# Retimed emission schedule for the last three batch groups, with a PE transpose of the attention scores and a bn_stats-based final layer norm in the tail

A Trainium2 kernel in Tile, reviewed for correctness before it was run.

## The reference

~~~python
import numpy as np
import jax
import jax.numpy as jnp
def _softmax(x, axis=-1):
    return jax.nn.softmax(x, axis=axis)
def _gelu(x):
    return jax.nn.gelu(x, approximate=True)
def _silu(x):
    return jax.nn.silu(x)
def _sigmoid(x):
    return jax.nn.sigmoid(x)
def _layernorm(x, axis=-1, eps=1e-5):
    m = jnp.mean(x, axis=axis, keepdims=True)
    v = jnp.var(x, axis=axis, keepdims=True)
    return (x - m) / jnp.sqrt(v + eps)
def _scatter_add(tgt, idx, src, axis=0):
    return tgt.at[idx].add(src)
def _segment_sum(src, seg, n):
    return jax.ops.segment_sum(src, seg, n)
kernel_name = 'mk_adj_resnorm_d4_adj_512_889e3e'
def setup_inputs(seed: int = 0):
    np.random.seed(seed)
    _w = jnp.asarray
    def _rec_inputs():
        import jax
        import jax.numpy as jnp
        _gk = jax.random.key(seed)
        x = -0.0003929 + 0.9999 * jax.random.normal(jax.random.fold_in(_gk, 1), (128, 128, 512), jnp.float32)
        _w = (1.0 + jnp.arange(128, dtype=jnp.float32)) ** -0.5
        _w = _w / _w.mean()
        _pij = jnp.clip(0.03125 * _w[:, None] * _w[None, :], 0.0, 1.0)
        _a = jax.random.uniform(jax.random.fold_in(_gk, 2), (128, 128)) < _pij
        _a = jnp.logical_or(_a, jnp.eye(128, dtype=bool))
        _af = _a.astype(jnp.float32)
        _af = _af * jax.random.uniform(jax.random.fold_in(_gk, 3), (128, 128), jnp.float32, 0.05, 1)
        adj = _af
        return x, adj
    x, adj = _rec_inputs()
    def _L0_gnn_setup():
        import jax, jax.numpy as jnp
        import numpy as np
        B, N, D, O = (8, 4096, 512, 512)
        key = jax.random.key(seed)
        k1, k2, k3, k4 = jax.random.split(key, 4)
        x = jax.random.normal(k1, (B, N, D), dtype=jnp.float32)
        adj = jax.random.uniform(k2, (N, N), dtype=jnp.float32)
        weight = jax.random.normal(k3, (D, O), dtype=jnp.float32) * 0.02
        bias = jax.random.normal(k4, (O,), dtype=jnp.float32) * 0.02
        return {'x': x, 'adj': adj, 'weight': weight, 'bias': bias}
    _L0_gnn_all = _L0_gnn_setup()
    _L0_gnn_in = {k: v for k, v in _L0_gnn_all.items() if k in ('weight', 'bias', )}
    del _L0_gnn_all
    def _L1_gnn_setup():
        import jax, jax.numpy as jnp
        import numpy as np
        B, N, D = (8, 2048, 512)
        key = jax.random.key(seed)
        k1, k2, k3, k4, k5 = jax.random.split(key, 5)
        neuron_states = jax.random.normal(k1, (B, N, D), dtype=jnp.float32)
        adjacency = jax.random.randint(k2, (N, N), 0, 2).astype(jnp.float32)
        scale = 1.0 / np.sqrt(D)
        Wq = jax.random.normal(k3, (D, D), dtype=jnp.float32) * scale
        Wk = jax.random.normal(k4, (D, D), dtype=jnp.float32) * scale
        Wv = jax.random.normal(k5, (D, D), dtype=jnp.float32) * scale
        return {'neuron_states': neuron_states, 'adjacency': adjacency, 'Wq': Wq, 'Wk': Wk, 'Wv': Wv}
    _L1_gnn_all = _L1_gnn_setup()
    _L1_gnn_in = {k: v for k, v in _L1_gnn_all.items() if k in ('Wq', 'Wk', 'Wv', )}
    del _L1_gnn_all
    def _L2_gnn_setup():
        import jax, jax.numpy as jnp
        import numpy as np
        ALPHA = 0.2
        key = jax.random.key(seed)
        k0, k1, k2, k3 = jax.random.split(key, 4)
        B, N, C, F = (64, 1024, 512, 512)
        x = jax.random.normal(k0, (B, N, C), dtype=jnp.float32)
        W = jax.random.normal(k1, (C, F), dtype=jnp.float32) * (1.414 / np.sqrt(C + F))
        a = jax.random.normal(k2, (2 * F, 1), dtype=jnp.float32) * (1.414 / np.sqrt(2 * F + 1))
        beta = jnp.ones((1,), dtype=jnp.float32)
        mask = (jax.random.uniform(k3, (N, N)) < 0.3).astype(jnp.float32)
        return {'x': x, 'W': W, 'a': a, 'beta': beta, 'mask': mask}
    _L2_gnn_all = _L2_gnn_setup()
    _L2_gnn_in = {k: v for k, v in _L2_gnn_all.items() if k in ('W', 'a', 'beta', )}
    del _L2_gnn_all
    def _L3_gnn_setup():
        import jax, jax.numpy as jnp
        import numpy as np
        key = jax.random.key(seed)
        k1, k2, k3, k4 = jax.random.split(key, 4)
        B, D, N = (4, 128, 512)
        scale = 1.0 / np.sqrt(2 * D)
        x = jax.random.normal(k1, (B, D, N), dtype=jnp.float32)
        W1 = jax.random.normal(k2, (D, D), dtype=jnp.float32) * scale
        W2 = jax.random.normal(k3, (D, D), dtype=jnp.float32) * scale
        b = jax.random.normal(k4, (D,), dtype=jnp.float32) * scale
        return {'x': x, 'W1': W1, 'W2': W2, 'b': b}
    _L3_gnn_all = _L3_gnn_setup()
    _L3_gnn_in = {k: v for k, v in _L3_gnn_all.items() if k in ('b', )}
    del _L3_gnn_all
    return {
        "x": x,
        "adj": adj,
        "L0_gnn_weight": _L0_gnn_in["weight"],
        "L0_gnn_bias": _L0_gnn_in["bias"],
        "L1_gnn_Wq": _L1_gnn_in["Wq"],
        "L1_gnn_Wk": _L1_gnn_in["Wk"],
        "L1_gnn_Wv": _L1_gnn_in["Wv"],
        "L2_gnn_W": _L2_gnn_in["W"],
        "L2_gnn_a": _L2_gnn_in["a"],
        "L2_gnn_beta": _L2_gnn_in["beta"],
        "L3_gnn_b": _L3_gnn_in["b"],
    }
def reference(x, adj, L0_gnn_weight, L0_gnn_bias, L1_gnn_Wq, L1_gnn_Wk, L1_gnn_Wv, L2_gnn_W, L2_gnn_a, L2_gnn_beta, L3_gnn_b):
    import jax
    import jax.numpy as jnp
    def _L0_gnn_ref(x, adj, weight, bias):
        import jax, jax.numpy as jnp
        import numpy as np
        B, N, D, O = (8, 4096, 512, 512)
        y = jnp.einsum('nm,bmd->bnd', adj, x)
        out = jnp.einsum('bnd,do->bno', y, weight) + bias
        return out
    def _L1_gnn_ref(neuron_states, adjacency, Wq, Wk, Wv):
        import jax, jax.numpy as jnp
        import numpy as np
        B, N, D = (8, 2048, 512)
        q = jnp.einsum('bnd,ed->bne', neuron_states, Wq)
        k = jnp.einsum('bnd,ed->bne', neuron_states, Wk)
        v = jnp.einsum('bnd,ed->bne', neuron_states, Wv)
        rel = jnp.einsum('bnd,bmd->bnm', q, k)
        rel = adjacency.T[None, :, :] * rel
        rel = rel / jnp.linalg.norm(rel, axis=2, keepdims=True)
        return jnp.einsum('bnm,bmd->bnd', rel, v)
    def _L2_gnn_ref(x, W, a, beta, mask):
        import jax, jax.numpy as jnp
        import numpy as np
        ALPHA = 0.2
        F_ = W.shape[1]
        h = jnp.einsum('bnc,cf->bnf', x, W)
        a1, a2 = (a[:F_, 0], a[F_:, 0])
        s1 = jnp.einsum('bnf,f->bn', h, a1)
        s2 = jnp.einsum('bnf,f->bn', h, a2)
        e = jax.nn.leaky_relu(s1[:, :, None] + s2[:, None, :], negative_slope=ALPHA)
        e = e * mask[None, :, :]
        att = jax.nn.softmax(e, axis=2)
        h_prime = jnp.einsum('bij,bjf->bif', att, h)
        return jax.nn.elu(h_prime + beta * h)
    def _L3_gnn_ref(x, W1, W2, b):
        import jax, jax.numpy as jnp
        import numpy as np
        A = jnp.einsum('od,bdn->bon', W1, x)
        C = jnp.einsum('od,bdn->bon', W2, x) + b[None, :, None]
        pre = A[:, :, None, :] + (C - A)[:, :, :, None]
        out = jnp.max(jax.nn.relu(pre), axis=-1)
        return out
    x = _layernorm(x + _L0_gnn_ref(x, adj, L0_gnn_weight, L0_gnn_bias), axis=-1)
    x = _layernorm(x + _L1_gnn_ref(x, adj, L1_gnn_Wq, L1_gnn_Wk, L1_gnn_Wv), axis=-1)
    x = _layernorm(x + _L2_gnn_ref(x, L2_gnn_W, L2_gnn_a, L2_gnn_beta, adj), axis=-1)
    x = _layernorm(x + _L3_gnn_ref(x, adj, adj, L3_gnn_b), axis=-1)
    return x
~~~

## The kernel before

This version passed the check below.

~~~python
from contextlib import ExitStack
import concourse.bass as bass
import concourse.tile as tile
from concourse import mybir
from concourse.masks import make_identity
from concourse._compat import with_exitstack
FP = mybir.dt.float32
AF = mybir.ActivationFunctionType
ALU = mybir.AluOpType
AX = mybir.AxisListType
EPS = 1e-5
ALPHA = 0.2
class InOrder:
    def __init__(self, tc, engine):
        self.tc, self.engine = tc, engine
    def __getattr__(self, name):
        op = getattr(self.engine, name)
        return lambda *args, **kw: self.tc.keep_in_program_order(op(*args, **kw))
@with_exitstack
def kernel_body(
    ctx: ExitStack,
    tc: tile.TileContext,
    x: bass.AP,
    adj: bass.AP,
    w0: bass.AP,
    bias0: bass.AP,
    wq: bass.AP,
    wk: bass.AP,
    wv: bass.AP,
    w2: bass.AP,
    a2: bass.AP,
    beta: bass.AP,
    b3: bass.AP,
    out: bass.AP,
):
    nc = tc.nc
    pe, dve, act, pool = (InOrder(tc, e) for e in (nc.tensor, nc.vector, nc.scalar, nc.gpsimd))
    sync = InOrder(tc, nc.sync)
    B, N, D = x.shape
    P = 128
    assert N == P and D % P == 0
    K = D // P
    Q = P // 32
    H = D // 2
    G = 4
    NG = B // G
    WARM = 8
    assert B % G == 0 and K == 4
    const = ctx.enter_context(tc.tile_pool(name="const", bufs=1))
    data = ctx.enter_context(tc.tile_pool(name="data", bufs=2))
    work = ctx.enter_context(tc.tile_pool(name="work", bufs=1))
    small = ctx.enter_context(tc.tile_pool(name="small", bufs=4))
    psum = ctx.enter_context(tc.tile_pool(name="psum", bufs=1, space=bass.MemoryType.PSUM))
    dram = ctx.enter_context(tc.tile_pool(name="dram", bufs=2, space=bass.MemoryType.DRAM))
    def bank(name):
        return psum.tile([P, D], FP, tag="ps", name=name, bufs=3)
    def on_all(row, n):
        return bass.AP(tensor=row.tensor, offset=row.offset, ap=[[0, P], [1, n]])
    adj_sb = const.tile([P, P], FP)
    nc.sync.dma_start(adj_sb, adj)
    x1, x2, x3 = {}, {}, {}
    def load(g):
        x1[g] = data.tile([P, G, D], FP, tag="x1", name=f"x1_{g}", bufs=3)
        if g == 0:
            for b in range(G):
                nc.sync.dma_start(x1[g][:, b, :], x[b])
                if b == 1:
                    nc.sync.dma_start(bias_sb, on_all(bias0, D))
        else:
            sync.dma_start(x1[g], x[g * G : (g + 1) * G].rearrange("b n d -> n b d"))
    bias_sb = const.tile([P, D], FP)
    load(0)
    w0_sb = const.tile([P, K, D], FP)
    nc.scalar.dma_start(w0_sb, w0.rearrange("(k p) f -> p k f", p=P))
    wq_sb = work.tile([P, K, D], FP, tag="tv", name="wq_sb")
    nc.sync.dma_start(wq_sb, wq.rearrange("(k p) f -> p k f", p=P))
    wk_sb = work.tile([P, K, D], FP, tag="c", name="wk_sb")
    nc.sync.dma_start(wk_sb, wk.rearrange("(k p) f -> p k f", p=P))
    wv_sb = work.tile([P, K, D], FP, tag="xB", name="wv_sb")
    nc.sync.dma_start(wv_sb, wv.rearrange("(k p) f -> p k f", p=P))
    w2_sb = const.tile([P, K, D], FP)
    nc.sync.dma_start(w2_sb, w2.rearrange("(k p) f -> p k f", p=P))
    a_sb = data.tile([P, 2, D], FP, tag="x3", name="a_sb")
    nc.sync.dma_start(a_sb.rearrange("p s d -> p (s d)"), on_all(a2, 2 * D))
    beta_sb = const.tile([P, 1], FP)
    nc.sync.dma_start(beta_sb, on_all(beta, 1))
    b3_sb = const.tile([P, 1], FP)
    nc.sync.dma_start(b3_sb, b3.rearrange("(p o) -> p o", o=1))
    bias_halves = {0: bias_sb[:, :H], 2: bias_sb[:, H:]}
    ident = const.tile([P, P], FP)
    make_identity(nc, ident)
    for tag, n in (("r0", 2), ("r12", 1)):
        for i in range(n):
            r = psum.tile([P, 2, H], FP, tag=tag, name=f"first_{tag}_{i}", bufs=n)
            pe.matmul(r, ident, ident[:, None, :].to_broadcast([P, G, P]), start=True, stop=True)
    mhalf = const.tile([P, G], FP)
    dve.memset(mhalf, -0.5)
    adjT = const.tile([P, P], FP)
    pt = bank("p_adjT")
    pe.transpose(pt[:, :P], adj_sb, ident)
    dve.tensor_copy(adjT, pt[:, :P])
    warm = bank("p_warm")
    for i in range(WARM):
        pe.matmul(warm[:, :P], ident, ident, start=True, stop=True)
    adj_b = adj_sb[:, None, :].to_broadcast([P, G, P])
    adjT_b = adjT[:, None, :].to_broadcast([P, G, P])
    m_qk = const.tile([P, K, D], FP)
    wvT = const.tile([P, K, D], FP)
    wa = psum.tile([P, 2, D], FP, tag="wa", name="wa")
    wa_sum = const.tile([P, 2], FP)
    beta_i = const.tile([P, P], FP)
    beta_b = beta_i[:, None, :].to_broadcast([P, G, P])
    def weight_blocks(at, key, w, keep=0, tag=None):
        def blk(kh, ch):
            return w[:, 2 * kh : 2 * kh + 2, H * ch : H * ch + H]
        t = {}
        def factor(i):
            if i == 0:
                home, args = (const, {}) if tag is None else (data, dict(tag=tag))
                u = home.tile([P, 3 + keep, 2, H], FP, name=f"t_{key}", **args)
                t.update({2: u[:, 0], 3: u[:, 1], 4: u[:, 2]})
                t[1] = u[:, 3] if keep else blk(0, 1)
                bw[key] = {
                    1: blk(0, 0), 2: blk(1, 0), 3: blk(1, 1), 4: t[4], 5: t[1], 6: t[2], 7: t[3],
                }
            to, left, op, right = (
                (3, blk(1, 1), ALU.subtract, blk(0, 1)),
                (2, t[3], ALU.add, blk(0, 0)),
                (4, blk(1, 0), ALU.subtract, t[2]),
                (1, blk(0, 1), ALU.subtract, blk(0, 0)),
            )[i]
            dve.tensor_tensor(t[to], left, right, op)
        for i in range(4):
            emit(at[i], factor, i)
    bw = {}
    def prepare_v(c):
        pv = bank(f"p_wv{c}")
        for e in range(K):
            pe.transpose(pv[:, e * P : (e + 1) * P], wv_sb[:, e, c * P : (c + 1) * P], ident)
        act.copy(wvT[:, c, :], pv)
    col = const.tile([P, 2, K], FP)
    def prepare_dots(k):
        for i in range(2):
            scr = work.tile([P, D], FP, tag="scr", name=f"scr_wa_{i}_{k}", bufs=2)
            dve.scalar_tensor_tensor(
                scr,
                w2_sb[:, k, :],
                1.0,
                a_sb[:, i, :],
                op0=ALU.mult,
                op1=ALU.mult,
                accum_out=col[:, i, k : k + 1],
            )
    def prepare_rows():
        for i in range(2):
            for k in range(K):
                pe.transpose(
                    wa[:, i, k * P : (k + 1) * P],
                    col[:, i, k : k + 1].to_broadcast([P, P]),
                    ident,
                )
    pieces = []
    def emit(at, f, *args):
        pieces.append((at, lambda: f(*args)))
    def each(at, f):
        for b in range(len(at)):
            emit(at[b], f, b)
    def row(at, step, n=G):
        return [at + i * step for i in range(n)]
    TABLE = dict(
        load=[-20], y=row(0.5, 1), y_sums=row(4.3, 0.5), y_w=row(7, 1, 7),
        stats0=row(14.4, 0.4), norm0=[16.2], apply0=row(16.8, 0.33),
        turn=row(21.4, 1), turn_blocks=row(18.4, 0.6),
        move=row(20.5, 0.1), x_sums=row(25.3, 0.5), m=row(28, 1, 7), scores=row(36.5, 1),
        masked=[39.95], squares=[40.4], turn_rel=[40.3],
        move_rel=row(41.2, 0.1), inverse=[42.5], v=row(42, 1, 7), attend=row(50.6, 1),
        residual=row(51.0, 1), dots=[51.7, 53.8, 54.9, 55.6], norm1=[54.6], scale=[57.2],
        apply1=row(65.4, 0.33),
        spread=[57.3], leaky=[62.6], weighted=[62.9], greatest=[63.9], exps=[64.0],
        divide=[65.2], turn_att=[68.6], with_beta=[69.0], turn_blocks_2=[65.7], move_2=[65.8], gather=row(71.5, 1),
        z_sums=row(75.3, 0.5), z_w=row(77, 1, 7), exp=[86.0, 87.0, 96.0, 99.6],
        elu=[86.4, 87.4, 96.8, 100.3], norm2=[101.4], apply2=row(102.4, 0.33),
        widen=[104.2, 104.9, 105.6, 106.3], top=[104.7, 105.4, 106.1, 106.8],
        norm3=[107.4], apply3=row(108.4, 0.33), store=[109.8],
    )
    FIRST = {
        0: dict(stats0=row(15.8, 0.02), norm0=[15.95], apply0=row(18.0, 0.1), turn=row(20.4, 0.3),
                dots=row(57.8, 0.1), scale=[58.9], spread=[61.6]),
        1: dict(y=row(-9.5, 0.3), y_sums=row(-4.0, 0.1), apply0=row(18.0, 0.1), turn=row(20.3, 0.3),
                x_sums=row(22.5, 0.5)),
    }
    LAST = {
        NG - 3: dict(
            exp=[0.8, 1.5, 2.2, 11.0], elu=[9.7, 12.3, 14.6, 17.2], norm2=[19.5],
            apply2=row(21.0, 0.8), widen=[24.5, 27.1, 29.7, 32.3], top=[25.5, 28.0, 30.6, 33.2],
            stats3=[27.0, 29.9, 32.2, 35.8], norm3=[42.0], apply3=row(44.0, 0.8), store=[47.4],
        ),
        NG - 2: dict(
            scale=[5.6], apply1=row(24.3, 0.8), spread=[6.9], leaky=[7.4], weighted=[9.0],
            greatest=[10.5], exps=[11.2], divide=[13.6], turn_att=[18.3], with_beta=[18.9],
            gather=row(36.7, 0.9), z_sums=row(39.95, 1.3),
            z_w=[40.0, 41.8, 43.5, 45.2, 47.0, 49.4, 51.1], exp=[51.5, 52.2, 56.2, 58.6],
            elu=row(56.9, 2.3), norm2=[66.1], apply2=row(67.7, 0.8), widen=row(73.0, 0.86),
            top=[73.7, 74.6, 78.0, 78.9], stats3=row(79.8, 0.9), norm3=[83.4],
            apply3=row(84.8, 0.8), store=[88.2],
        ),
        NG - 1: dict(
            m=[0.0, 1.73, 3.46, 5.2, 7.4, 9.1, 10.8], scores=row(12.7, 0.9), masked=[16.4],
            squares=[17.2], turn_rel=[17.1], move_rel=row(18.0, 0.1), inverse=[20.0], v=[16.7, 18.4, 21.0, 22.7, 25.3, 27.9, 30.5],
            attend=row(33.2, 0.86), residual=row(34.1, 1.65), norm1=[40.65], dots=row(40.7, 1.53),
            scale=[47.0], apply1=row(47.5, 0.8), spread=[48.9], leaky=[49.4], weighted=[51.0],
            greatest=[52.4], exps=row(53.2, 0.6), divide=row(53.9, 0.6),
            turn_att=row(54.4, 0.6), with_beta=row(54.9, 0.6), gather=[55.2, 56.1, 60.5, 65.0],
            z_w=[57.0, 61.5, 66.0, 69.5], exp=[60.6, 65.0, 69.6, 73.2],
            elu=[66.3, 68.8, 71.3, 75.5], norm2=[68.5, 71.0, 73.5, 77.7],
            apply2=[70.0, 72.5, 75.0, 79.4], widen=[77.0, 77.9, 78.8, 80.5],
            top=[83.5, 84.4, 85.3, 87.0], stats3=[86.1, 87.9, 88.8, 89.7],
            norm3=[86.9, 88.7, 89.6, 90.5], apply3=[88.3, 90.1, 91.0, 91.9],
            store=[89.2, 91.0, 91.9, 92.8],
        ),
    }
    SLOT = 2.48
    LAST_M = 28.0 * (NG - 1) + 28
    def times(g):
        t = {key: [28.0 * g + v for v in at] for key, at in TABLE.items()}
        t.update({key: [28.0 * g + v for v in at] for key, at in FIRST.get(g, {}).items()})
        t.update({key: [LAST_M + v / SLOT for v in at] for key, at in LAST.get(g, {}).items()})
        return t
    ORDER = (1, 2, 6, 5, 7, 3, 4)
    REGION = {1: 0, 6: 0, 7: 0, 4: 0, 2: 1, 5: 2, 3: 2}
    BLOCK = {1: (0, 0), 2: (0, 0), 6: (0, 1), 3: (0, 1), 5: (1, 1), 7: (1, 1), 4: (1, 0)}
    def left_factors(at, s, aT, tag, name, keep):
        def blk(nh, kh):
            return s[aT][:, 2 * kh : 2 * kh + 2, 2 * P * nh : 2 * P * (nh + 1)]
        def first():
            sums = work.tile([P, 3 + keep, 2, 2 * P], FP, tag=tag, name=f"s_{name}")
            s1, s2, s4 = (sums[:, i] for i in range(3))
            s3 = sums[:, 3] if keep else blk(1, 0)
            s["f"] = {1: blk(0, 0), 2: blk(0, 1), 3: s4, 4: blk(1, 1), 5: s1, 6: s2, 7: s3}
            pool.tensor_tensor(s1, blk(1, 0), blk(1, 1), ALU.add)
        emit(at[0], first)
        emit(at[1], lambda: pool.tensor_tensor(s["f"][6], s["f"][5], blk(0, 0), ALU.subtract))
        emit(at[2], lambda: pool.tensor_tensor(s["f"][7], blk(0, 0), blk(1, 0), ALU.subtract))
        emit(at[3], lambda: pool.tensor_tensor(s["f"][3], blk(0, 1), s["f"][6], ALU.subtract))
    def by_rows(p, a, b, first):
        for j in range(2):
            for k in range(2):
                pe.matmul(
                    p[:, j, :],
                    a[:, k, j * P : (j + 1) * P],
                    b[:, k, :],
                    start=(first and j == 0 and k == 0),
                    stop=(j == 1 and k == 1),
                    skip_group_check=True,
                )
    def by_columns(p, a, b, first):
        for c in range(2):
            for k in range(2):
                pe.matmul(
                    p[:, c, :],
                    b[:, k, c * P : (c + 1) * P],
                    a[:, k, :],
                    start=(first and c == 0 and k == 0),
                    stop=(c == 1 and k == 1),
                    skip_group_check=True,
                )
    def product(at, name, mul, s, w, c, fresh, begin=None, before=None, lead=0.7):
        r = {}
        def fill(where):
            r[where] = region(where)
            act.copy(r[where], before[where][:, None, :].to_broadcast([P, 2, H]))
        def region(where):
            return psum.tile(
                [P, 2, H],
                FP,
                tag="r0" if where == 0 else "r12",
                name=f"r{where}_{name}",
                bufs=2 if where == 0 else 1,
            )
        def step(i):
            if i == 1 and begin is not None:
                begin()
            where = REGION[i]
            first = i in (1, 2, 5)
            if first and before is not None and where in before:
                first = False
            elif first:
                r[where] = region(where)
            mul(r[where], s["f"][i], bw[w][i], first)
        def out(i):
            p, dst = r[REGION[i]], c(*BLOCK[i])
            if fresh and i in (1, 6, 5, 4):
                act.copy(dst, p)
            else:
                dve.tensor_tensor(dst, p, dst, ALU.add)
        for n, i in enumerate(ORDER):
            if before is not None and i in (1, 5):
                emit(at[n] - (0.7 if i == 5 else lead), fill, REGION[i])
            emit(at[n], step, i)
            emit(at[n] + 0.72, out, i)
    def rows_of(t):
        return lambda nh, ch: t()[:, 2 * nh : 2 * nh + 2, H * ch : H * ch + H]
    def stats(s, g, b, t):
        if b == 0:
            s["mv"] = small.tile([P, G, 2], FP, tag="mv", name=f"mv_{g}", bufs=6)
        st = small.tile([P, 6], FP, tag="st", name=f"st_{g}_{b}")
        dve.bn_stats(st, t)
        dve.bn_aggr(s["mv"][:, b, :], st)
    def norm(at, apply_at, s, g, t):
        n = G // len(at)
        def spread(i):
            sl = slice(i * n, i * n + n)
            ve = small.tile([P, n], FP, tag=f"ve{n}", name=f"ve_{g}_{i}")
            dve.tensor_scalar(ve, s["mv"][:, sl, 1], EPS, None, op0=ALU.add)
            s["r", i] = small.tile([P, n], FP, tag=f"rstd{n}", name=f"rstd_{g}_{i}")
            pool.tensor_tensor(s["r", i], ve, mhalf[:, sl], ALU.pow)
        def shift(i):
            sl = slice(i * n, i * n + n)
            s["nm", i] = small.tile([P, n], FP, tag=f"nmean{n}", name=f"nmean_{g}_{i}")
            dve.scalar_tensor_tensor(
                s["nm", i], s["mv"][:, sl, 0], -1.0, s["r", i], op0=ALU.mult, op1=ALU.mult
            )
        def apply(b):
            i, j = b // n, b % n
            act.activation(
                t()[:, b, :],
                t()[:, b, :],
                AF.Identity,
                bias=s["nm", i][:, j : j + 1],
                scale=s["r", i][:, j : j + 1],
            )
        each(at, spread)
        for i in range(len(at)):
            emit(apply_at[i * n] - 0.1, shift, i)
        each(apply_at, apply)
    def layer0(g, t):
        s = {}
        def aggregate(b):
            if b == 0:
                s["yT"] = work.tile([P, K, G * P], FP, tag="aT_yz", name=f"yT_{g}")
            p = bank(f"p_y_{g}_{b}")
            for k in range(K):
                pe.matmul(
                    p[:, k * P : (k + 1) * P],
                    x1[g][:, b, k * P : (k + 1) * P],
                    adjT,
                    start=True,
                    stop=True,
                )
            act.copy(
                s["yT"][:, :, b * P : (b + 1) * P], p.rearrange("p (k n) -> p k n", k=K)
            )
        if g > 0:
            emit(t["load"][0], load, g)
        each(t["y"], aggregate)
        left_factors(t["y_sums"], s, "yT", "s_yz", f"y_{g}", 0)
        product(
            t["y_w"],
            f"y_{g}",
            by_rows,
            s,
            "0",
            rows_of(lambda: x1[g]),
            False,
            before=bias_halves,
            lead=4.4 if g == 0 else 0.7,
        )
        each(t["stats0"], lambda b: stats(s, f"0_{g}", b, x1[g][:, b, :]))
        norm(t["norm0"], t["apply0"], s, f"0_{g}", lambda: x1[g])
    def layer1(g, t):
        s = {}
        def turn_blocks(b):
            if b == 0:
                s["xB"] = work.tile([P, Q, K, G, P // Q], FP, tag="xB", name=f"xB_{g}")
                s["xT"] = work.tile([P, K, G * P], FP, tag="aT_x", name=f"xT_{g}")
            dve.transpose(
                s["xB"][:, :, :, b, :].rearrange("p q k u -> p k q u"),
                x1[g][:, b, :].rearrange("p (k q u) -> p k q u", k=K, q=Q),
            )
        def move(a):
            n = P // Q
            for q in range(Q):
                sync.dma_start(
                    s["xT"][q * n : (q + 1) * n].rearrange("p k (b n) -> p (k b) n", b=G)[
                        :, :, a * n : (a + 1) * n
                    ],
                    s["xB"][a * n : (a + 1) * n, q].rearrange("p k b n -> p (k b) n"),
                )
        def turn(b):
            if b == 0:
                s["xT"] = work.tile([P, K, G * P], FP, tag="aT_x", name=f"xT_{g}")
            p = bank(f"p_xT_{g}_{b}")
            for k in range(K):
                pe.transpose(
                    p[:, k * P : (k + 1) * P], x1[g][:, b, k * P : (k + 1) * P], ident
                )
            act.copy(
                s["xT"][:, :, b * P : (b + 1) * P], p.rearrange("p (k n) -> p k n", k=K)
            )
        def begin_middle():
            s["tT"] = work.tile([P, K, G * P], FP, tag="tv", name=f"tT_{g}")
        def middle_block(nh, ch):
            return s["tT"][:, 2 * ch : 2 * ch + 2, 2 * P * nh : 2 * P * (nh + 1)]
        def scores(b):
            if b == 0:
                s["p"] = bank(f"p_rel_{g}")
            for k in range(K):
                pe.matmul(
                    s["p"][:, b * P : (b + 1) * P],
                    s["tT"][:, k, b * P : (b + 1) * P],
                    s["xT"][:, k, b * P : (b + 1) * P],
                    start=(k == 0),
                    stop=(k == K - 1),
                )
        def masked():
            s["rel"] = work.tile([P, G, P], FP, tag="rel", name=f"rel_{g}", bufs=2)
            dve.tensor_tensor(
                s["rel"], s["p"].rearrange("p (b n) -> p b n", b=G), adjT_b, ALU.mult
            )
        def squares():
            s["n2"] = small.tile([P, G], FP, tag="n2", name=f"n2_{g}")
            for b in range(G):
                scr = work.tile([P, P], FP, tag="sq", name=f"sq_{g}_{b}", bufs=2)
                act.activation(
                    scr, s["rel"][:, b, :], AF.Square, accum_out=s["n2"][:, b : b + 1]
                )
        def turn_rel():
            s["relB"] = work.tile([P, 2, Q, 2 * P // Q], FP, tag="relB", name=f"relB_{g}")
            s["relT"] = work.tile([P, 2, 2 * P], FP, tag="relT", name=f"relT_{g}")
            for b in range(G):
                dve.transpose(
                    s["relB"][:, b // 2].rearrange("p q (u j) -> p q u j", j=2)[:, :, :, b % 2],
                    s["rel"][:, b, :].rearrange("p (q u) -> p q u", q=Q),
                )
        def move_rel(a):
            n = P // Q
            for q in range(Q):
                sync.dma_start(
                    s["relT"][q * n : (q + 1) * n, :, 2 * a * n : 2 * (a + 1) * n],
                    s["relB"][a * n : (a + 1) * n, :, q, :],
                )
        def inverse():
            s["rn"] = small.tile([P, G], FP, tag="rn", name=f"rn_{g}")
            pool.tensor_tensor(s["rn"], s["n2"], mhalf, ALU.pow)
        def begin_values():
            s["v"] = work.tile([P, G, D], FP, tag="tv", name=f"v_{g}")
        def attend(b):
            s["o", b] = bank(f"p_o1_{g}_{b}")
            pe.matmul(
                s["o", b],
                s["relT"][:, b // 2, :].rearrange("p (n j) -> p n j", j=2)[:, :, b % 2],
                s["v"][:, b, :],
                start=True,
                stop=True,
            )
        def residual(b):
            if b == 0:
                x2[g] = data.tile([P, G, D], FP, tag="x2", name=f"x2_{g}")
            dve.scalar_tensor_tensor(
                x2[g][:, b, :],
                s["o", b],
                s["rn"][:, b : b + 1],
                x1[g][:, b, :],
                op0=ALU.mult,
                op1=ALU.add,
            )
            stats(s, f"1_{g}", b, x2[g][:, b, :])
        def dots(b):
            if b == 0:
                s["d"] = small.tile([P, 2, G], FP, tag="d12", name=f"d12_{g}")
            for i in range(2):
                scr = work.tile([P, D], FP, tag="scr", name=f"scr_{g}_{b}_{i}", bufs=2)
                dve.scalar_tensor_tensor(
                    scr,
                    x2[g][:, b, :],
                    1.0,
                    wa[:, i, :],
                    op0=ALU.mult,
                    op1=ALU.mult,
                    accum_out=s["d"][:, i, b : b + 1],
                )
        def scale_dots():
            for i in range(2):
                dve.scalar_tensor_tensor(
                    s["d"][:, i, :],
                    s["mv"][:, :, 0],
                    wa_sum[:, i : i + 1],
                    s["d"][:, i, :],
                    op0=ALU.mult,
                    op1=ALU.add,
                )
            dve.tensor_tensor(
                s["d"], s["d"], s["r", 0][:, None, :].to_broadcast([P, 2, G]), ALU.mult
            )
            s12[g] = s["d"]
        if g < 2:
            each(t["turn"], turn)
        else:
            each(t["turn_blocks"], turn_blocks)
            each(t["move"], move)
        left_factors(t["x_sums"], s, "xT", "s_x", f"x_{g}", 1)
        product(t["m"], f"m_{g}", by_columns, s, "m", middle_block, True, begin_middle)
        each(t["scores"], scores)
        emit(t["masked"][0], masked)
        emit(t["squares"][0], squares)
        emit(t["turn_rel"][0], turn_rel)
        each(t["move_rel"], move_rel)
        emit(t["inverse"][0], inverse)
        product(t["v"], f"v_{g}", by_rows, s, "v", rows_of(lambda: s["v"]), True, begin_values)
        each(t["attend"], attend)
        each(t["residual"], residual)
        each(t["dots"], dots)
        emit(t["scale"][0], scale_dots)
        norm(t["norm1"], t["apply1"], s, f"1_{g}", lambda: x2[g])
    s12 = {}
    def layer2(g, t):
        s = {}
        late = g >= NG - 2
        def spread():
            if late or g == 0:
                p = bank(f"p_s2_{g}")
                for b in range(G):
                    pe.transpose(
                        p[:, b * P : (b + 1) * P],
                        s12[g][:, 1, b : b + 1].to_broadcast([P, P]),
                        ident,
                    )
                s["s2"] = p.rearrange("p (b n) -> p b n", b=G)
            else:
                line = dram.tile([P, G], FP, tag="s2", name=f"s2d_{g}")
                sync.dma_start(line, s12[g][:, 1, :])
                wide = work.tile([P, P, G], FP, tag="s2", name=f"s2_{g}")
                sync.dma_start(
                    wide.rearrange("p n b -> p (n b)"),
                    line.rearrange("n b -> (n b)")[None, :].to_broadcast([P, P * G]),
                )
                s["s2"] = wide.rearrange("p n b -> p b n")
        def leaky():
            e = work.tile([P, G, P], FP, tag="e", name=f"e_{g}")
            dve.tensor_tensor(
                e,
                s["s2"],
                s12[g][:, 0, :, None].to_broadcast([P, G, P]),
                ALU.add,
            )
            dve.scalar_tensor_tensor(e, e, ALPHA, e, op0=ALU.mult, op1=ALU.max)
            s["e"] = e
        def weighted():
            pool.tensor_tensor(s["e"], s["e"], adj_b, ALU.mult)
        def greatest():
            s["nm"] = small.tile([P, G], FP, tag="nm", name=f"nm_{g}")
            dve.tensor_reduce(s["nm"], s["e"], AX.X, ALU.max, negate=True)
        def exps(i):
            if i == 0:
                s["sums"] = small.tile([P, G], FP, tag="sums", name=f"sums_{g}")
            for b in range(i * n, i * n + n):
                act.activation(
                    s["e"][:, b, :],
                    s["e"][:, b, :],
                    AF.Exp,
                    bias=s["nm"][:, b : b + 1],
                    accum_out=s["sums"][:, b : b + 1],
                )
        def divide(i):
            rs = small.tile([P, n], FP, tag=f"rs{n}", name=f"rs_{g}_{i}")
            dve.reciprocal(rs, s["sums"][:, i * n : i * n + n])
            if not late:
                for b in range(G):
                    e = s["e"][:, b, :]
                    dve.scalar_tensor_tensor(
                        e, e, rs[:, b : b + 1], beta_i, op0=ALU.mult, op1=ALU.add
                    )
                return
            e = s["e"][:, i * n : i * n + n, :]
            engine = pool if n == G else dve
            engine.tensor_tensor(e, e, rs[:, :, None].to_broadcast([P, n, P]), ALU.mult)
        def turn_att(i):
            if i == 0:
                s["p"] = bank(f"p_eT_{g}")
            for b in range(i * n, i * n + n):
                pe.transpose(s["p"][:, b * P : (b + 1) * P], s["e"][:, b, :], ident)
        def with_beta(i):
            if i == 0:
                s["eT"] = work.tile([P, G, P], FP, tag="eT", name=f"eT_{g}")
            dve.tensor_tensor(
                s["eT"][:, i * n : i * n + n, :],
                s["p"].rearrange("p (b n) -> p b n", b=G)[:, i * n : i * n + n, :],
                beta_b[:, i * n : i * n + n, :],
                ALU.add,
            )
        def turn_blocks():
            s["eB"] = work.tile([P, Q, G, P // Q], FP, tag="eB", name=f"eB_{g}")
            dve.transpose(
                s["eB"].rearrange("p q b u -> p b q u"),
                s["e"].rearrange("p b (q u) -> p b q u", q=Q),
            )
        def move():
            m = P // Q
            blocks = dram.tile([P, Q, G * m], FP, tag="eB", name=f"eBd_{g}")
            sync.dma_start(blocks, s["eB"].rearrange("p q b u -> p q (b u)"))
            eT = work.tile([P, Q, G, m], FP, tag="eT", name=f"eT_{g}")
            for q in range(Q):
                sync.dma_start(
                    eT[q * m : (q + 1) * m].rearrange("p a b u -> p a (b u)"),
                    blocks.rearrange("(a j) q n -> q j a n", a=Q)[q],
                )
            s["eT"] = eT.rearrange("p a b u -> p b a u")
        def gather(b):
            if b == 0:
                s["zT"] = work.tile([P, K, G * P], FP, tag="aT_yz", name=f"zT_{g}")
            p = bank(f"p_z_{g}_{b}")
            for k in range(K):
                pe.matmul(
                    p[:, k * P : (k + 1) * P],
                    x2[g][:, b, k * P : (k + 1) * P],
                    s["eT"][:, b, :],
                    start=True,
                    stop=True,
                )
            act.copy(
                s["zT"][:, :, b * P : (b + 1) * P], p.rearrange("p (k n) -> p k n", k=K)
            )
        def begin():
            s["c"] = work.tile([P, G, D], FP, tag="c", name=f"c_{g}")
            for b in range(G):
                s["c", b] = s["c"][:, b, :]
        def direct(b):
            s["c", b] = psum.tile([P, D], FP, tag="r0", name=f"c_{g}_{b}", bufs=2)
            for k in range(K):
                pe.matmul(
                    s["c", b],
                    s["zT"][:, k, b * P : (b + 1) * P],
                    w2_sb[:, k, :],
                    start=(k == 0),
                    stop=(k == K - 1),
                )
        def exp(b):
            s["m", b] = work.tile([P, D], FP, tag="m", name=f"m_{g}_{b}", bufs=3)
            act.activation(s["m", b], s["c", b], AF.Exp)
        def elu(b):
            if b == 0:
                x3[g] = data.tile([P, G, D], FP, tag="x3", name=f"x3_{g}")
            x = x3[g][:, b, :]
            dve.scalar_tensor_tensor(
                x, s["c", b], 0.0, x2[g][:, b, :], op0=ALU.max, op1=ALU.add
            )
            dve.scalar_tensor_tensor(x, s["m", b], 1.0, x, op0=ALU.min, op1=ALU.add)
            stats(s, f"2_{g}", b, x)
        n = G // len(t["exps"])
        emit(t["spread"][0], spread)
        emit(t["leaky"][0], leaky)
        emit(t["weighted"][0], weighted)
        emit(t["greatest"][0], greatest)
        each(t["exps"], exps)
        each(t["divide"], divide)
        if late:
            each(t["turn_att"], turn_att)
            each(t["with_beta"], with_beta)
        else:
            emit(t["turn_blocks_2"][0], turn_blocks)
            emit(t["move_2"][0], move)
        each(t["gather"], gather)
        if g < NG - 1:
            left_factors(t["z_sums"], s, "zT", "s_yz", f"z_{g}", 0)
            product(t["z_w"], f"z_{g}", by_rows, s, "2", rows_of(lambda: s["c"]), True, begin)
        else:
            each(t["z_w"], direct)
        each(t["exp"], exp)
        each(t["elu"], elu)
        norm(t["norm2"], t["apply2"], s, f"2_{g}", lambda: x3[g])
    def layer3(g, t):
        s = {}
        def widen(b):
            s["a", b] = bank(f"p_a_{g}_{b}")
            pe.matmul(s["a", b], adjT, x3[g][:, b, :], start=True, stop=True)
        def squares(b):
            if b == 0:
                for key in ("sq", "sum", "top", "r"):
                    s[key] = small.tile([P, G], FP, tag=f"l3_{key}", name=f"{key}_{g}", bufs=2)
            scr = work.tile([P, D], FP, tag="scr3", name=f"scr3_{g}_{b}")
            act.activation(scr, x3[g][:, b, :], AF.Square, accum_out=s["sq"][:, b : b + 1])
        def top(b):
            x = x3[g][:, b, :]
            mx = small.tile([P, 1], FP, tag="mx", name=f"mx_{g}_{b}")
            dve.tensor_reduce(mx, s["a", b], AX.X, ALU.max)
            tp = s["top"][:, b : b + 1]
            act.activation(tp, mx, AF.Relu, bias=b3_sb)
            act.activation(x, x, AF.Identity, bias=tp, accum_out=s["sum"][:, b : b + 1])
        def spread(i):
            sl = slice(i * n, i * n + n)
            s["mean", i] = small.tile([P, n], FP, tag=f"l3_mean{n}", name=f"mean3_{g}_{i}")
            dve.tensor_scalar(s["mean", i], s["sum"][:, sl], -1.0 / D, None, op0=ALU.mult)
            d = small.tile([P, n], FP, tag=f"l3_d{n}", name=f"d3_{g}_{i}")
            dve.tensor_tensor(d, s["mean", i], s["top"][:, sl], ALU.add)
            dve.scalar_tensor_tensor(d, d, -1.0, d, op0=ALU.mult, op1=ALU.mult)
            dve.tensor_scalar(s["sq"][:, sl], s["sq"][:, sl], 1.0 / D, EPS, op0=ALU.mult, op1=ALU.add)
            dve.tensor_tensor(d, d, s["sq"][:, sl], ALU.add)
            pool.tensor_tensor(s["r"][:, sl], d, mhalf[:, sl], ALU.pow)
        def shift(i):
            sl = slice(i * n, i * n + n)
            dve.tensor_tensor(s["mean", i], s["mean", i], s["r"][:, sl], ALU.mult)
        def apply(b):
            x = x3[g][:, b, :]
            act.activation(
                x,
                x,
                AF.Identity,
                bias=s["mean", b // n][:, b % n : b % n + 1],
                scale=s["r"][:, b : b + 1],
            )
        def store(i):
            for b in range(i * n, i * n + n):
                sync.dma_start(out[g * G + b], x3[g][:, b, :])
        n = G // len(t["store"])
        each(t["widen"], widen)
        for b in range(G):
            emit(t["widen"][b] - 0.1, squares, b)
        each(t["top"], top)
        each(t["norm3"], spread)
        for i in range(len(t["norm3"])):
            emit(t["apply3"][i * n] - 0.1, shift, i)
        each(t["apply3"], apply)
        each(t["store"], store)
    emit(
        6.0,
        lambda: dve.tensor_tensor(
            bias_halves[2], bias_halves[2], bias_halves[0], ALU.subtract
        ),
    )
    weight_blocks(row(-1, 0), "0", w0_sb)
    weight_blocks([11.85, 11.86, 12.85, 12.86], "k", wk_sb, 1, "x2")
    qk = {"qT": wq_sb}
    left_factors(row(12.0, 0.1), qk, "qT", "s_x", "q", 1)
    product(row(14, 1, 7), "qk", by_rows, qk, "k", rows_of(lambda: m_qk), True)
    weight_blocks([19.8, 19.81, 20.9, 20.91], "m", m_qk)
    each(row(21.0, 0.1), prepare_v)
    each([29.8, 30.4, 34.0, 34.5], prepare_dots)
    emit(34.9, lambda: dve.tensor_scalar(beta_i, ident, beta_sb, None, op0=ALU.mult))
    weight_blocks(row(36.0, 1.0), "v", wvT)
    emit(49.0, prepare_rows)
    emit(57.76, lambda: dve.tensor_reduce(wa_sum, wa, AX.X, ALU.add, negate=True))
    weight_blocks(row(72.3, 0.1), "2", w2_sb, 1)
    for g in range(NG):
        for layer in (layer0, layer1, layer2, layer3):
            layer(g, times(g))
    for _, f in sorted(pieces, key=lambda p: p[0]):
        f()
_INS = ['x', 'adj', 'L0_gnn_weight', 'L0_gnn_bias', 'L1_gnn_Wq', 'L1_gnn_Wk', 'L1_gnn_Wv',
        'L2_gnn_W', 'L2_gnn_a', 'L2_gnn_beta', 'L3_gnn_b']
_OUTS = [((128, 128, 512), 'float32')]
def kernel(**inputs):
    import numpy as _np
    import concourse.bacc as _bacc
    import concourse.tile as _tile
    from concourse import mybir as _mybir
    from concourse.bass_utils import run_bass_kernel_spmd as _run
    nc = _bacc.Bacc("TRN2", target_bir_lowering=False, num_devices=1)
    arrays, args = {}, []
    for name in _INS:
        a = _np.ascontiguousarray(inputs[name])
        arrays[f"in_{name}_dram"] = a
        args.append(nc.dram_tensor(f"in_{name}_dram", a.shape, _mybir.dt.from_np(a.dtype), kind="ExternalInput").ap())
    for i, (shape, dtype) in enumerate(_OUTS):
        dt = _mybir.dt.from_np(_np.dtype(dtype))
        args.append(nc.dram_tensor(f"out_{i}_dram", shape, dt, kind="ExternalOutput").ap())
    with _tile.TileContext(nc) as tc:
        kernel_body(tc, *args)
    r = _run(nc, [arrays], core_ids=[0])
    got = tuple(r.results[0][f"out_{i}_dram"] for i in range(len(_OUTS)))
    return got[0]
~~~

## The change

The change shortens the kernel's tail, where the last three groups no longer have later groups to overlap with. It moves part of group NG-3's layer 3 later so that it fills gaps, and pulls groups NG-2 and NG-1 earlier. In the last group the DVE-transpose-plus-DMA turn of `rel` becomes a PE transpose with one ACT copy. For the last two groups the layer 3 norm takes its variance from `bn_stats` before the row maximum is known, so only a short shift and one activation remain after `top`.

~~~diff
--- before.py
+++ after.py
@@ -190,34 +190,36 @@
                 x_sums=row(22.5, 0.5)),
     }
     LAST = {
         NG - 3: dict(
-            exp=[0.8, 1.5, 2.2, 11.0], elu=[9.7, 12.3, 14.6, 17.2], norm2=[19.5],
-            apply2=row(21.0, 0.8), widen=[24.5, 27.1, 29.7, 32.3], top=[25.5, 28.0, 30.6, 33.2],
-            stats3=[27.0, 29.9, 32.2, 35.8], norm3=[42.0], apply3=row(44.0, 0.8), store=[47.4],
+            exp=[0.8, 10.5, 13.0, 18.0], elu=[4.4, 12.3, 17.2, 20.9], norm2=[23.3],
+            apply2=row(24.6, 0.8), squares3=row(28.0, 0.8), widen=[44.7, 50.2, 51.0, 55.5],
+            top=[45.6, 51.2, 51.9, 56.6], norm3=[58.8], apply3=row(60.0, 0.8), store=[63.5],
         ),
         NG - 2: dict(
-            scale=[5.6], apply1=row(24.3, 0.8), spread=[6.9], leaky=[7.4], weighted=[9.0],
-            greatest=[10.5], exps=[11.2], divide=[13.6], turn_att=[18.3], with_beta=[18.9],
-            gather=row(36.7, 0.9), z_sums=row(39.95, 1.3),
-            z_w=[40.0, 41.8, 43.5, 45.2, 47.0, 49.4, 51.1], exp=[51.5, 52.2, 56.2, 58.6],
-            elu=row(56.9, 2.3), norm2=[66.1], apply2=row(67.7, 0.8), widen=row(73.0, 0.86),
-            top=[73.7, 74.6, 78.0, 78.9], stats3=row(79.8, 0.9), norm3=[83.4],
-            apply3=row(84.8, 0.8), store=[88.2],
+            scale=[4.2], apply1=row(4.5, 0.9), spread=[6.9], leaky=[7.4], weighted=[9.0],
+            greatest=[11.5], exps=[12.2], divide=[14.6], turn_att=[18.35], with_beta=[19.6],
+            gather=row(33.1, 0.9), z_sums=row(37.0, 0.05),
+            z_w=[37.2, 38.9, 41.0, 42.7, 44.9, 46.6, 48.3], exp=[50.3, 51.0, 53.0, 57.0],
+            elu=[51.95, 54.2, 58.8, 64.35], norm2=[66.6], apply2=row(67.9, 0.8),
+            widen=[69.3, 70.2, 74.5, 77.3], top=[74.3, 74.9, 76.2, 77.7], stats3=row(75.7, 0.05),
+            norm3=[75.95], apply3=row(79.0, 0.8), store=[82.0],
         ),
         NG - 1: dict(
             m=[0.0, 1.73, 3.46, 5.2, 7.4, 9.1, 10.8], scores=row(12.7, 0.9), masked=[16.4],
-            squares=[17.2], turn_rel=[17.1], move_rel=row(18.0, 0.1), inverse=[20.0], v=[16.7, 18.4, 21.0, 22.7, 25.3, 27.9, 30.5],
-            attend=row(33.2, 0.86), residual=row(34.1, 1.65), norm1=[40.65], dots=row(40.7, 1.53),
-            scale=[47.0], apply1=row(47.5, 0.8), spread=[48.9], leaky=[49.4], weighted=[51.0],
-            greatest=[52.4], exps=row(53.2, 0.6), divide=row(53.9, 0.6),
-            turn_att=row(54.4, 0.6), with_beta=row(54.9, 0.6), gather=[55.2, 56.1, 60.5, 65.0],
-            z_w=[57.0, 61.5, 66.0, 69.5], exp=[60.6, 65.0, 69.6, 73.2],
-            elu=[66.3, 68.8, 71.3, 75.5], norm2=[68.5, 71.0, 73.5, 77.7],
-            apply2=[70.0, 72.5, 75.0, 79.4], widen=[77.0, 77.9, 78.8, 80.5],
-            top=[83.5, 84.4, 85.3, 87.0], stats3=[86.1, 87.9, 88.8, 89.7],
-            norm3=[86.9, 88.7, 89.6, 90.5], apply3=[88.3, 90.1, 91.0, 91.9],
-            store=[89.2, 91.0, 91.9, 92.8],
+            squares=[17.2], turn_rel=[20.3], inverse=[19.0],
+            v=[16.7, 18.4, 20.6, 22.3, 24.0, 25.8, 27.5],
+            attend=row(29.4, 0.86), residual=row(30.4, 0.87), stats1=row(33.9, 0.1),
+            norm1=[34.3], dots=row(34.4, 0.1), scale=[42.7], apply1=row(39.0, 0.8),
+            spread=[44.0], leaky=[44.1], weighted=[45.6],
+            greatest=[47.0], exps=row(48.0, 0.6), divide=row(48.7, 0.6),
+            turn_att=row(49.2, 0.6), with_beta=row(49.7, 0.6), gather=[50.0, 50.9, 55.2, 59.6],
+            z_w=[51.8, 56.1, 60.4, 63.9], exp=[55.3, 59.6, 63.9, 67.5],
+            elu=[56.5, 62.0, 67.5, 70.9], norm2=[58.75, 64.3, 69.8, 73.2],
+            apply2=[60.2, 65.8, 71.3, 74.7], widen=[67.45, 68.4, 73.4, 76.0],
+            stats3=[61.1, 66.65, 74.1, 76.5], norm3=[62.0, 67.45, 74.2, 76.6],
+            top=[69.86, 73.25, 75.5, 77.0],
+            apply3=[70.9, 74.3, 76.4, 78.0], store=[71.8, 75.2, 77.3, 78.9],
         ),
     }
     SLOT = 2.48
     LAST_M = 28.0 * (NG - 1) + 28
@@ -431,8 +433,17 @@
                 dve.transpose(
                     s["relB"][:, b // 2].rearrange("p q (u j) -> p q u j", j=2)[:, :, :, b % 2],
                     s["rel"][:, b, :].rearrange("p (q u) -> p q u", q=Q),
                 )
+        def turn_last():
+            p = bank(f"p_relT_{g}")
+            for b in range(G):
+                pe.transpose(p[:, b * P : (b + 1) * P], s["rel"][:, b, :], ident)
+            s["relT"] = work.tile([P, 2, 2 * P], FP, tag="relT", name=f"relT_{g}")
+            act.copy(
+                s["relT"].rearrange("p h (n j) -> p h j n", j=2),
+                p.rearrange("p (h j n) -> p h j n", h=2, j=2),
+            )
         def move_rel(a):
             n = P // Q
             for q in range(Q):
                 sync.dma_start(
@@ -463,9 +474,10 @@
                 x1[g][:, b, :],
                 op0=ALU.mult,
                 op1=ALU.add,
             )
-            stats(s, f"1_{g}", b, x2[g][:, b, :])
+            if g < NG - 1:
+                stats(s, f"1_{g}", b, x2[g][:, b, :])
         def dots(b):
             if b == 0:
                 s["d"] = small.tile([P, 2, G], FP, tag="d12", name=f"d12_{g}")
             for i in range(2):
@@ -502,14 +514,19 @@
         product(t["m"], f"m_{g}", by_columns, s, "m", middle_block, True, begin_middle)
         each(t["scores"], scores)
         emit(t["masked"][0], masked)
         emit(t["squares"][0], squares)
-        emit(t["turn_rel"][0], turn_rel)
-        each(t["move_rel"], move_rel)
+        if g < NG - 1:
+            emit(t["turn_rel"][0], turn_rel)
+            each(t["move_rel"], move_rel)
+        else:
+            emit(t["turn_rel"][0], turn_last)
         emit(t["inverse"][0], inverse)
         product(t["v"], f"v_{g}", by_rows, s, "v", rows_of(lambda: s["v"]), True, begin_values)
         each(t["attend"], attend)
         each(t["residual"], residual)
+        if g == NG - 1:
+            each(t["stats1"], lambda b: stats(s, f"1_{g}", b, x2[g][:, b, :]))
         each(t["dots"], dots)
         emit(t["scale"][0], scale_dots)
         norm(t["norm1"], t["apply1"], s, f"1_{g}", lambda: x2[g])
     s12 = {}
@@ -710,17 +727,54 @@
             )
         def store(i):
             for b in range(i * n, i * n + n):
                 sync.dma_start(out[g * G + b], x3[g][:, b, :])
+        def spread_early(i):
+            sl = slice(i * n, i * n + n)
+            ve = small.tile([P, n], FP, tag=f"ve{n}", name=f"ve3_{g}_{i}")
+            dve.tensor_scalar(ve, s["mv"][:, sl, 1], EPS, None, op0=ALU.add)
+            s["r", i] = small.tile([P, n], FP, tag=f"l3_r{n}", name=f"r3_{g}_{i}")
+            pool.tensor_tensor(s["r", i], ve, mhalf[:, sl], ALU.pow)
+        def top_late(b):
+            if b == 0:
+                s["top"] = small.tile([P, G], FP, tag="l3_top", name=f"top_{g}", bufs=2)
+            mx = small.tile([P, 1], FP, tag="mx", name=f"mx_{g}_{b}")
+            dve.tensor_reduce(mx, s["a", b], AX.X, ALU.max)
+            tp = s["top"][:, b : b + 1]
+            dve.tensor_scalar(tp, mx, b3_sb, 0.0, op0=ALU.add, op1=ALU.max)
+        def shift_late(i):
+            sl = slice(i * n, i * n + n)
+            s["mean", i] = small.tile([P, n], FP, tag=f"l3_mean{n}", name=f"mean3_{g}_{i}")
+            m = s["mean", i]
+            dve.tensor_tensor(m, s["mv"][:, sl, 0], s["top"][:, sl], ALU.add)
+            dve.tensor_tensor(m, s["top"][:, sl], m, ALU.subtract)
+            dve.tensor_tensor(m, m, s["r", i], ALU.mult)
+        def apply_late(b):
+            x = x3[g][:, b, :]
+            act.activation(
+                x,
+                x,
+                AF.Identity,
+                bias=s["mean", b // n][:, b % n : b % n + 1],
+                scale=s["r", b // n][:, b % n : b % n + 1],
+            )
         n = G // len(t["store"])
         each(t["widen"], widen)
-        for b in range(G):
-            emit(t["widen"][b] - 0.1, squares, b)
-        each(t["top"], top)
-        each(t["norm3"], spread)
-        for i in range(len(t["norm3"])):
-            emit(t["apply3"][i * n] - 0.1, shift, i)
-        each(t["apply3"], apply)
+        if g < NG - 2:
+            squared = t.get("squares3", [v - 0.1 for v in t["widen"]])
+            each(squared, squares)
+            each(t["top"], top)
+            each(t["norm3"], spread)
+            for i in range(len(t["norm3"])):
+                emit(t["apply3"][i * n] - 0.1, shift, i)
+            each(t["apply3"], apply)
+        else:
+            each(t["stats3"], lambda b: stats(s, f"3_{g}", b, x3[g][:, b, :]))
+            each(t["norm3"], spread_early)
+            each(t["top"], top_late)
+            for i in range(len(t["norm3"])):
+                emit(t["top"][i * n + n - 1] + 0.01, shift_late, i)
+            each(t["apply3"], apply_late)
         each(t["store"], store)
     emit(
         6.0,
         lambda: dve.tensor_tensor(
~~~

## The check

The check is the build for the chip, then a run in the instruction-level simulator with its race detector on. The run must end, and the outputs must be finite and agree with the reference within bounds. The ways it can end:

A. it passes
B. a data race: two accesses to the same memory (SBUF, PSUM or DRAM) that nothing orders, a PSUM bank conflict among them
C. a semaphore race: a wait that different increments can meet, or an increment or clear that is not ordered with a wait and can change what the wait sees
D. deadlock or hang: instructions wait on each other for ever, whether the build finds the cycle, the simulator stops, or the run times out
E. NaN or inf turns up in an output or on the way
F. wrong values: finite, but they differ from the reference by more than the check allows
G. a read of memory that was never written or still holds another tile's data, or an access out of bounds
H. the build refuses the kernel: no space, an operand or instruction that the hardware rules do not allow, or a check of the builder such as low-precision accumulation
I. the chip stops the program with an error

## The review, before the run

`pieces` is sorted by time, and every engine is wrapped in `InOrder`, so each engine's order is the sorted order. The main risk is a tile whose first write sorts before the last access of the tile whose slot it needs. Times below are in LAST units (offset from `LAST_M` = 896, times 2.48). NG = 32, so the groups are 29, 30 and 31.

**PSUM tag `ps`, 3 slots.** The crowded stretches are these.
- Around 50: `p_eT_31` lives 49.2–51.5, `p_a_29_1` 50.2–51.2, and `p_a_29_2` 51.0–51.9. The gathers at 50.0 and 50.9 free their bank within their own piece. The peak is 3.
- Around 70: writes come at 67.45, 68.4, 69.3, 70.2, 73.4, 74.5, 76.0 and 77.3. Releases come at 69.86, 73.25, 74.3, 74.9, 75.5, 76.2, 77.0 and 77.7. The peak is 3.
- The new `p_relT` at 20.3 follows the release of `p_eT_30` at 19.6. Safe.

**Products.** Each `out` sits 0.72 × 2.48 = 1.79 after its step.
- For `v` of group 31 and `z_w` of group 30, the smallest gap between two steps of one region is 3.4. Each read therefore precedes the next accumulation.
- `r12` is free before each reuse.
- `r0` (2 slots): `direct(2)` at 60.4 follows `elu(0)` at 56.5, and `direct(3)` at 63.9 follows `elu(1)` at 62.0. Safe.

**Other tags.** All of these are safe:
- `m` (3 slots) peaks at 2.
- `x2_31` is first written at 30.4, after the last read of `x2_29` at 20.9.
- `zT_31` at 50.0 follows step 4 of `z_30` at 48.3.
- `tv`, `eT`, `relT`, `mv` (6 slots) and `l3_top` all fit.
- The new small tags add only a few hundred bytes per partition.

**`x3`, 2 slots.** `x3[g] = data.tile([P, G, D], FP, tag="x3", ...)` takes the `data` pool's `bufs=2`.
- `x3_28` is last read by its store at 893.8 absolute, before the tail. `x3_30` takes that slot at `elu` 51.95 and holds it until its store at 82.0.
- `x3_29` is written from 4.4. Its `store=[63.5]` is its last access.
- `x3_31` is first written by `elu(0)` of group 31 at 56.5. At that point `x3_29` and `x3_30` fill both slots.

`elu` writes through `dve`, so DVE's in-order stream stops at 56.5 until `x3_29` is released. That release needs DVE work that sorts later: the `tensor_reduce` of `top(3)` of group 29 at 56.6, `spread` at 58.8 and `shift` at about 59.75. `apply` on ACT (60.0–62.4) needs those results, and the store needs `apply`.

DVE therefore waits for a release that only later DVE instructions can bring about. In the earlier table group 29 stored at 47.4 and group 31's `elu` began at 66.3, so at most two `x3` tiles were live at once.

A third 8 KiB buffer is not in the diff. The large tiles already total about 201 KiB of the roughly 208 KiB per partition that the Trainium skill's "SBUF — State Buffer" page gives as usable.

DVE has no freedom to run `top(3)` ahead of `elu(0)`: `keep_in_program_order` is there to remove that freedom.

**Layout and numerics.**
- `turn_last` maps bank column `(h j n)` to `relT[h, n, j]` with b = 2h + j, which is what `attend` reads. Correct.
- `shift_late` gives (top − (mean + top))·r, so `apply_late` gives (x − mean)·r. A per-row shift does not change the variance, so `stats3` may run before `top`.
- In group 31 `stats3` follows `apply2`, `norm3` precedes `top`, and `widen` precedes `apply3`, for every batch.
- In group 31 `dots` (34.4–34.7) reads `x2` before `apply1` at 39.0 overwrites it in place.
- No dictionary key is read before the piece that sets it.

The place that deserves the least trust is `x3` across `elu=[56.5, ...]` of NG-1 and `norm3=[58.8]`, `store=[63.5]` of NG-3.

Chances: A 8%, B 1%, C 1%, D 84%, E 1%, F 2%, G 1%, H 2%, I 0%.

Forecast: D.

## The result

The version deadlocked.

~~~text
DeadlockException: Deadlock detected!
Tile x3_31_16015 (needed by I-16016, InstTensorScalarPtr from kernel.py::18) is waiting for a slot of tag 'x3' of pool 'data' (bufs=2); all of that tag's slots are held by x3_29_15605, x3_30_15986.
Tile c_31_2_16058 (needed by I-16059, InstMatmult from kernel.py::18) is waiting for a slot of tag 'r0' of pool 'psum' (bufs=2); all of that tag's slots are held by c_31_0_15977, c_31_1_16010.
If the tiles on a line above must be live at the same time, raise bufs= for their tag or give some of them another tag.
  line 820, in kernel: with _tile.TileContext(nc) as tc:
~~~

## The repair

A later version passed the same check. Against the failing version:

~~~diff
--- before.py
+++ after.py
@@ -192,8 +192,8 @@
     LAST = {
         NG - 3: dict(
             exp=[0.8, 10.5, 13.0, 18.0], elu=[4.4, 12.3, 17.2, 20.9], norm2=[23.3],
-            apply2=row(24.6, 0.8), squares3=row(28.0, 0.8), widen=[44.7, 50.2, 51.0, 55.5],
-            top=[45.6, 51.2, 51.9, 56.6], norm3=[58.8], apply3=row(60.0, 0.8), store=[63.5],
+            apply2=row(24.6, 0.8), squares3=row(28.0, 0.8), widen=[44.7, 54.9, 55.0, 59.3],
+            top=[45.6, 58.77, 58.78, 61.05], norm3=[64.32], apply3=row(66.0, 0.8), store=[69.0],
         ),
         NG - 2: dict(
             scale=[4.2], apply1=row(4.5, 0.9), spread=[6.9], leaky=[7.4], weighted=[9.0],
@@ -656,7 +656,10 @@
             act.activation(s["m", b], s["c", b], AF.Exp)
         def elu(b):
             if b == 0:
-                x3[g] = data.tile([P, G, D], FP, tag="x3", name=f"x3_{g}")
+                if g < NG - 1:
+                    x3[g] = data.tile([P, G, D], FP, tag="x3", name=f"x3_{g}")
+                else:
+                    x3[g] = work.tile([P, G, D], FP, tag="xB", name=f"x3_{g}")
             x = x3[g][:, b, :]
             dve.scalar_tensor_tensor(
                 x, s["c", b], 0.0, x2[g][:, b, :], op0=ALU.max, op1=ALU.add
~~~

## Which parts matter

Each of these was run through the same check:

- only the part of the repair at lines 195 to 196 (from `apply2=row(24.6, 0.8), squares3=row(28.0, 0.8), widen=[44.7, 50.2, 51.`) of the failing version: deadlocked, as before
- only the part of the repair at lines 659 to 659 (from `x3[g] = data.tile([P, G, D], FP, tag="x3", name=f"x3_{g}")`) of the failing version: passed the check

## Why

**The lines.** `x3[g] = data.tile([P, G, D], FP, tag="x3", name=f"x3_{g}")` draws from a pool opened with `bufs=2`. The new tables let three groups hold an `x3` tile at once. With NG = 32 the three `LAST` groups are 29, 30 and 31.

**Code order.** Pieces are sorted by time, and the wrapped engines keep that order. In the `LAST` units, the relevant pieces sort as follows:

- 4.4: `elu(0)` of group 29 makes the first write of `x3_29`.
- 51.95: `elu(0)` of group 30 makes the first write of `x3_30`.
- 56.5: `elu(0)` of group 31 makes the first write of `x3_31`. This is the waiter.
- 56.6: `top(3)` of group 29 starts with a `tensor_reduce` on DVE.
- 58.8: `spread` of group 29 runs its statistics on DVE.
- 60.0 to 62.4: `apply` of group 29 runs on ACT and uses those statistics.
- 63.5: `store` of group 29 makes the last access of `x3_29`. Group 30 stores at 82.0.

Both holders were first written before the waiter, and both still have accesses that sort after it.

**Who waits for whom.** The first instruction of `elu(0)` of group 31 is a `scalar_tensor_tensor` on DVE, and it needs a third `x3` slot. The slot of `x3_29` comes free only after its store. That store needs `apply`, which needs DVE work at 56.6 and later. That work stands behind the blocked instruction in DVE's kept order, so the cycle is closed. `x3_30` cannot help, because its own `elu(2)` at 58.8, `elu(3)` at 64.35 and store also come later.

The tool's first line says this: `x3_31_16015` waits while the slots are held by `x3_29_15605, x3_30_15986`. It places the instruction at `kernel.py::18`, which is the lambda in `InOrder`, so the tile name is what leads to the code.

The second line, about tag `r0`, follows from the first. `c_31_0` is read by the blocked `elu(0)`, and `c_31_1` is read by `elu(1)` at 62.0, further down the same DVE order. `direct(2)` at 60.4 therefore finds both slots taken.

In the earlier version group 29 stored at 47.4 and group 31's first `elu` stood at 66.3. Only groups 30 and 31 were then live together, and two slots were enough.

**The repair.** The edit at line 659 takes the last group's tile from another place: `x3[g] = work.tile([P, G, D], FP, tag="xB", name=f"x3_{g}")`. On its own it passed the check, so it is the part that matters.

It is a cure. Tag `x3` is left with only groups 29 and 30 in the tail, which fits two slots. The `xB` slot is idle by then: its last reads are the `move` DMAs of group 31 at 868 + 20.5 to 20.8, at most 888.8. The new first write sorts at 896 + 56.5/2.48, about 918.8. Both tiles are 8 KiB per partition (4·4·4·32 and 4·512 fp32 elements), so the change costs no memory.

The edit at lines 195 to 196 has no part in the cure and deadlocked on its own. It moves group 29's store from 63.5 to 69.0, still further past 56.5.

**Not settled.** No run shows why the retiming was added, or whether it saves time. Storing group 29 before group 31's `elu`, or delaying that `elu`, would also bring the count back to two; neither was run.

## On a chip

Nothing reached a chip, because the error was raised when the `TileContext` closed, during the build. If a program with these waits were emitted, DVE would wait for a store that depends on its own later instructions, and "Debugging Trainium Hangs" in the Trainium skill lists an unsatisfiable set of waits as a cause of hangs. This rests on the code order and that page; no chip run is shown.

## The review in hindsight

The review was right, and its forecast of D matches the result. The deciding step was to list first and last accesses for the `x3` tag. It then asked what the release needs: "DVE therefore waits for a release that only later DVE instructions can bring about." The tool named the same waiter and the same two holders.

It also compared the old times, 47.4 against 66.3, which explained why the earlier version had passed with the same two slots.

The `r0` line, "`direct(2)` at 60.4 follows `elu(0)` at 56.5 ... Safe", holds for the order of the pieces. It rests on `elu(0)` being able to run, and the review did not carry its `x3` finding back to that line. The tool's second line is that consequence.

The review's size count, about 201 KiB with 8 KiB more for a third buffer, fits a repair that borrows an idle slot.

## What to carry to other kernels

When a hand-written schedule is retimed, recount each tag: list the first write and last access of every tile and compare the number live at once with `bufs`. Moving one group's end later and another's start earlier can add a live tile although no allocation line changed. If the tag is over its count, see whether each holder's release needs later work on the engine of the waiting first write; if every holder's does, then on an engine kept in program order that is a deadlock. An idle slot of the same size under another tag may serve instead; check that its last access sorts before the new first write and that no later tile of that tag is needed while the new tile is live.
